# Modulated two-layer mixer and feed-forward block using nested Winograd products

A Trainium2 kernel in Tile, and a series of changes to it. Each change is traced through the code, then its result is given.

The kernel processes 8 blocks of 512 tokens: a first loop runs `norm1`, `ssm1`, `ssm2` and `norm2` per block and stores the residual in `x1_d` and the transposed normalised rows in `turned_d`, and a second loop runs `ff1` and `ff2` on pairs of blocks. Matrix products are split by Winograd's seven-product scheme, with operand sums formed partly in place and partial results carried in eight PSUM banks. Most SBUF is seven fixed regions such as `fw2_r` and `ring_r`, cut into views by KB offsets, so one byte range serves several purposes over time. Every operation is first recorded by `plan.add`, which derives dependencies from the cells it reads and writes in the order of the code. `plan.order` then simulates the engines and sorts operations by start, and the last loop of `kernel_body` emits them in that order; the framework adds the semaphores from the emitted accesses.

## The inputs

The reference program's inputs, by name, type and shape:

~~~text
x: float32 [2, 2048, 512]
cond_1024: float32 [2, 512]
L0_cond_ada_w: float32 [512, 3072]
L0_cond_ada_b: float32 [3072]
L0_cond_ssm_w1: float32 [512, 512]
L0_cond_ssm_b1: float32 [512]
L0_cond_ssm_w2: float32 [512, 512]
L0_cond_ssm_b2: float32 [512]
L0_cond_ff_w1: float32 [512, 1024]
L0_cond_ff_b1: float32 [1024]
L0_cond_ff_w2: float32 [1024, 512]
L0_cond_ff_b2: float32 [512]
~~~

## The kernel

This version passes the check below.

~~~python
from contextlib import ExitStack
import numpy as np
import concourse.bass as bass
import concourse.tile as tile
from concourse import mybir
from concourse._compat import with_exitstack
from concourse.masks import make_identity
F32 = mybir.dt.float32
AF = mybir.ActivationFunctionType
ALU = mybir.AluOpType
EPS = 1e-06
class Op:
    __slots__ = ("n", "engs", "fn", "cost", "lat", "shared", "size", "deps", "succ", "late", "on", "start", "end", "note", "ins")
class Plan:
    HOP = 70.0
    ISSUE, FLIGHT, LANDING, RATE = 640.0, 1300.0, 700.0, 330.0
    BULK, SOON = 1 << 17, 25000.0
    AHEAD = 2500.0
    def __init__(self, nc):
        self.nc = nc
        self.engines = {"p": nc.tensor, "v": nc.vector, "a": nc.scalar, "g": nc.gpsimd, "s": nc.sync}
        self.ops, self.wrote, self.read, self.known = [], {}, {}, {}
        self.stage = ""
    def cells(self, ap):
        name, space = ap.tensor.name, str(ap.space)
        if bass.MemoryType.PSUM in space:
            return (name,)
        key = (name, ap.offset, tuple(map(tuple, ap.ap)))
        if key in self.known:
            return self.known[key]
        dims = [tuple(d) for d in ap.ap]
        if bass.MemoryType.DRAM in space:
            first, unit, groups = ap.offset, 128, (0,)
        else:
            pitch, rows = dims[0]
            row, first = divmod(ap.offset, pitch)
            unit, groups = 4 if pitch < 2048 else 32, range(row // 32, (row + rows - 1) // 32 + 1)
            dims = dims[1:]
        at = np.array([first])
        for stride, count in dims:
            if stride and count > 1:
                at = (at[:, None] + stride * np.arange(count)[None, :]).ravel()
        found = tuple((name, g, int(c)) for c in np.unique(at // unit) for g in groups)
        self.known[key] = found
        return found
    def add(self, engs, fn, outs, ins, cost, lat, shared="", size=0, note=""):
        op = Op()
        op.n, op.engs, op.fn, op.cost, op.lat, op.shared, op.size = len(self.ops), engs, fn, cost, lat, shared, size
        op.deps, op.succ, op.note = set(), [], note or self.stage
        for ap in ins:
            for c in self.cells(ap):
                if c in self.wrote:
                    op.deps.add(self.wrote[c])
                self.read.setdefault(c, []).append(op.n)
        for ap in outs:
            for c in self.cells(ap):
                if c in self.wrote:
                    op.deps.add(self.wrote[c])
                op.deps.update(self.read.pop(c, ()))
                self.wrote[c] = op.n
        op.deps.discard(op.n)
        self.ops.append(op)
        return op
    def order(self):
        ops = self.ops
        for op in ops:
            if op.engs == "p":
                op.deps = {d for d in op.deps if ops[d].engs != "p"}
            for d in op.deps:
                ops[d].succ.append(op.n)
        t, due = 0.0, {}
        for op in ops:
            if op.engs == "p":
                due[op.n] = t
                t += op.cost["p"]
        for _ in range(2):
            for op in reversed(ops):
                late = due.get(op.n, 1e9)
                for s in op.succ:
                    late = min(late, ops[s].late - self.HOP - min(op.lat.values()) - op.size / self.RATE)
                op.late = late
            self.simulate()
            wait = self.anchor.start - due[self.anchor.n]
            due = {n: t + wait for n, t in due.items()}
        return sorted(ops, key=lambda op: (op.start, op.n))
    def simulate(self):
        ops, hop = self.ops, self.HOP
        left, ready = [len(op.deps) for op in ops], [0.0] * len(ops)
        free = dict.fromkeys("pvags", 0.0)
        self.lock, pipe = 0.0, dict.fromkeys("as", 0.0)
        tensor = [op for op in ops if op.engs == "p"]
        at, pools, found = 0, {e: [] for e in "vags"}, {}
        done = [False] * len(ops)
        def enter(op):
            if op.size > self.BULK and op.engs == "s" and op.late < 1e8:
                ready[op.n] = max(ready[op.n], op.late - self.SOON)
            for e in op.engs:
                if e != "p":
                    pools[e].append(op)
                    found.pop(e, None)
        def choose(e):
            pool = pools[e]
            if not pool:
                return None
            now = max(free[e], min(ready[op.n] for op in pool))
            can = [op for op in pool if ready[op.n] <= now]
            def rank(op):
                return op.late + (self.AHEAD if e == "v" and len(op.engs) > 1 else 0.0), op.n
            op = min(can, key=rank)
            if e in op.shared and self.lock > now:
                other = [o for o in can if e not in o.shared and now + o.cost[e] <= self.lock + 150]
                if other:
                    op = min(other, key=rank)
            end = now + op.cost[e]
            for u in pool:
                if now < ready[u.n] < end and u.late < min(end, op.late):
                    return (max(ready[u.n], self.lock if e in u.shared else 0.0), u)
            return (max(now, self.lock) if e in op.shared else now, op)
        for op in ops:
            if not op.deps:
                enter(op)
        count = len(ops)
        while count:
            best = None
            if at < len(tensor) and not left[tensor[at].n]:
                best = (max(free["p"], ready[tensor[at].n]), -1.0, "p", tensor[at])
            for e in "avgs":
                if e not in found:
                    found[e] = choose(e)
                c = found[e]
                if c and (best is None or (c[0], c[1].late) < best[:2]):
                    best = (c[0], c[1].late, e, c[1])
            start, _, e, op = best
            op.on, op.start = e, start
            free[e] = start + op.cost[e]
            if op.size:
                pipe[e] = max(start + self.FLIGHT, pipe[e]) + op.size / self.RATE
                op.end = pipe[e] + self.LANDING
            else:
                op.end = start + op.lat[e]
            if e in op.shared:
                self.lock = start + op.cost[e]
                found.clear()
            if e == "p":
                at += 1
            else:
                for x in op.engs:
                    pools[x].remove(op)
                    found.pop(x, None)
            count -= 1
            for s in op.succ:
                o = ops[s]
                gap = 0.0 if o.engs == e and not op.size else hop
                ready[s] = max(ready[s], op.end + gap)
                left[s] -= 1
                if not left[s] and o.engs != "p":
                    enter(o)
@with_exitstack
def kernel_body(
    ctx: ExitStack,
    tc: tile.TileContext,
    x: bass.AP,
    cond: bass.AP,
    ada_w: bass.AP,
    ada_b: bass.AP,
    w1: bass.AP,
    b1: bass.AP,
    w2: bass.AP,
    b2: bass.AP,
    fw1: bass.AP,
    fb1: bass.AP,
    fw2: bass.AP,
    fb2: bass.AP,
    out: bass.AP,
):
    nc = tc.nc
    P = 128
    B, N, D = x.shape
    H = fw1.shape[1]
    KD, KH = D // P, H // P
    C = 4
    TB = C * P
    HT = TB // 2
    NBLK = B * N // TB
    PER_B = N // TB
    G = 32
    SOON = tuple(range(NBLK))
    M = P // G
    W = 2 * P
    const = ctx.enter_context(tc.tile_pool(name="const", bufs=1))
    dram = ctx.enter_context(tc.tile_pool(name="dram", bufs=1, space=bass.MemoryType.DRAM))
    psum = ctx.enter_context(tc.tile_pool(name="psum", bufs=1, space=bass.MemoryType.PSUM))
    ctx.enter_context(tc.manual_schedule())
    plan = Plan(nc)
    x_blk = x.flatten_outer_dims().rearrange("(i p c) d -> i p c d", p=P, c=C)
    out_blk = out.flatten_outer_dims().rearrange("(i p c) d -> i p c d", p=P, c=C)
    def cols(ap):
        n = 1
        for d in ap.shape[1:]:
            n *= d
        return n
    def in_psum(*aps):
        return any(bass.MemoryType.PSUM in str(a.space) for a in aps)
    def tt(e, o, a, b, f):
        n, ps = cols(o), in_psum(a, b)
        cost = {"v": n / 0.96 + 70, "g": 2.12 * n + 145}
        plan.add(
            e,
            lambda E: E.tensor_tensor(o, a, b, f),
            [o],
            [a, b],
            cost,
            {"v": cost["v"] + 85, "g": cost["g"] + 45},
            "g" if ps else "vg",
        )
    def small(e, fn, o, ins, cost=None):
        cost = cost or {"v": 110, "g": 210}[e]
        plan.add(e, fn, [o], ins, {e: cost}, {e: cost + 75}, "g")
    def act(o, a, func, bias=0.0, scale=1.0):
        n = cols(o)
        ptrs = [p for p in (bias, scale) if not isinstance(p, float)]
        cost = n / 1.4 + (155, 215, 340)[len(ptrs)]
        plan.add(
            "a",
            lambda E: E.activation(o, a, func, bias=bias, scale=scale),
            [o],
            [a] + ptrs,
            {"a": cost},
            {"a": cost + 90},
        )
    def copy(o, a):
        cost = cols(o) / 1.4 + 150
        plan.add("a", lambda E: E.copy(o, a), [o], [a], {"a": cost}, {"a": cost + 60})
    def mm(o, lhsT, rhs, start, stop, at=None):
        n = cols(rhs)
        if at is None:
            cost = {128: 223.0, 256: 431.6, 512: 853.0}.get(n, 2 * (n / 1.2 + 3))
            kw = {}
        else:
            cost, kw = 68.0, {"tile_position": at}
        plan.add(
            "p",
            lambda E: E.matmul(o, lhsT, rhs, start=start, stop=stop, skip_group_check=True, **kw),
            [o],
            [lhsT, rhs],
            {"p": cost},
            {"p": cost + 165},
        )
    def turn_by_pe(o, a, identity, start, stop):
        plan.add(
            "p",
            lambda E: E.matmul(o, a, identity, start=start, stop=stop, is_transpose=True, skip_group_check=True),
            [o],
            [a, identity],
            {"p": 120.0},
            {"p": 290.0},
        )
    def dma(o, a, q="s"):
        size = max(cols(o.unsqueeze(0)), 1) * 4
        outs = [o] if o.tensor.name in scratch else []
        ins = [a] if a.tensor.name in scratch else []
        plan.add(q, lambda E: E.dma_start(out=o, in_=a), outs, ins, {q: plan.ISSUE}, {q: 2000.0}, size=size)
    def memset(o, value):
        cost = cols(o) * 0.5 + 150
        plan.add("g", lambda E: E.memset(o, value), [o], [], {"g": cost}, {"g": cost + 50}, "g")
    scratch = set()
    def region(name, kb):
        t = const.tile([P, kb * 256], F32, tag=name, name=name)
        scratch.add(t.tensor.name)
        return t
    def kept(name, *shape):
        t = const.tile([P, *shape], F32, tag=name, name=name)
        scratch.add(t.tensor.name)
        return t
    def far(name, *shape):
        t = dram.tile(list(shape), F32, tag=name, name=name)
        scratch.add(t.tensor.name)
        return t
    def kb(t, at, n):
        return t[:, at * 256 : (at + n) * 256]
    def cut(t, form, **sizes):
        return t.rearrange(form, **sizes)
    turned_r, ring_r, hidden_r = region("turned", 28), region("ring", 27), region("hidden", 32)
    near_r, far_r, rows_r = region("near", 27), region("far", 27), region("rows", 16)
    fw2_r = region("fw2", 43)
    banks = []
    for n in range(8):
        t = psum.tile([P, 2 * HT], F32, tag=f"bank{n}", name=f"bank{n}")
        scratch.add(t.tensor.name)
        banks.append(t)
    def pair(bank):
        return cut(banks[bank], "p (j t) -> p j t", j=2)
    x1_d = [far(f"x1_{i}", P, C, D) for i in range(NBLK)]
    turned_d = {i: far(f"turned_{i}", P, C, D) for i in SOON}
    fw1_d = far("fw1_parts", 7, P, 7, W)
    gates_d = {g: far(f"gates_{g}", B, D) for g in (2, 5)}
    slots = [kb(far_r, 16, 8), kb(ring_r, 14, 8), kb(rows_r, 0, 8), kb(rows_r, 8, 8), kb(fw2_r, 34, 8)]
    xs = [cut(slots[i % 5], "p (c d) -> p c d", c=C) for i in range(NBLK)]
    turned = [cut(kb(turned_r, 8 * (i % 2), 8), "p (a r) -> p a r", a=C) for i in range(NBLK)]
    turned_s = [
        cut(kb(turned_r, 16 + 6 * (i % 2), 6), "p (s a k r) -> p s a k r", s=3, a=C, k=2) for i in range(NBLK)
    ]
    w1_t = cut(kb(ring_r, 0, 8), "p (k d) -> p k d", k=KD)
    w1_s = cut(kb(ring_r, 8, 6), "p (s k d) -> p s k d", s=3, k=2)
    w2_t = [cut(kb(near_r, at, 8), "p (k d) -> p k d", k=KD) for at in (0, 14)]
    w2_s = cut(kb(near_r, 8, 6), "p (s k d) -> p s k d", s=3, k=2)
    hA = [cut(kb(hidden_r, 8 * (i % 2), 8), "p (k t) -> p k t", k=KD) for i in range(NBLK)]
    hA_s = [cut(kb(hidden_r, 16 + 6 * (i % 2), 6), "p (s k t) -> p s k t", s=3, k=2) for i in range(NBLK)]
    blocks = [kb(far_r, 8 * n, 8) for n in range(2)]
    ada_t = [cut(kb(fw2_r, 8 * g, 8), "p (k n) -> p k n", k=KD) for g in range(5)]
    ada_t.append(ada_t[0])
    rows_t = fw2_r[:, 40 * 256 : 40 * 256 + P]
    picks = cut(kb(fw2_r, 41, 2), "p (m q) -> p m q", m=M)
    ident = kb(far_r, 24, 1)[:, :P]
    silu = cut(kb(far_r, 24, 1)[:, P:], "p (k g) -> p k g", k=KD)
    gate_b = {g: kb(hidden_r, 28, 1)[:, n * P : (n + 1) * P] for n, g in enumerate((2, 5))}
    gate_rows = {g: kb(hidden_r, 29, 1)[:, n * P : (n + 1) * P] for n, g in enumerate((2, 5))}
    gb2 = [kb(ring_r, 22, 2), kb(ring_r, 24, 2)]
    gate_sb = kb(near_r, 22, 2)
    gb5 = [kept(f"gb5_{b}", D) for b in range(B)]
    leaf_row = kept("leaf_row", 3, P)
    cols_t = kept("cols", 64)
    mods = {g: kept(f"mod_{g}", KD, B) for g in (0, 1, 3, 4)}
    half_t = kept("half", C)
    marks = [kept(f"marks_{n}", 60) for n in range(4)]
    R_COND, R_ADA = 0, B * KD
    R_B1 = R_ADA + ada_w.shape[1] // P
    R_FB1 = R_B1 + KD
    ROWS = R_FB1 + KH
    b1T, fb1T = cols_t[:, R_B1:R_FB1], cols_t[:, R_FB1:ROWS]
    def thirds(t):
        return [t[:, n] for n in range(3)]
    def first(q, s, e="vg", cuts=1):
        parts(e, s[0], q["21"], q["22"], ALU.add, cuts)
        parts(e, s[1], s[0], q["11"], ALU.subtract, cuts)
        parts(e, q["21"], q["11"], q["21"], ALU.subtract, cuts)
        parts(e, s[2], q["12"], s[1], ALU.subtract, cuts)
        return {"P1": q["11"], "P2": q["12"], "P3": s[2], "P4": q["22"], "P5": s[0], "P6": s[1], "P7": q["21"]}
    def second(q, s, e="vg", cuts=1):
        parts(e, s[0], q["12"], q["11"], ALU.subtract, cuts)
        parts(e, s[1], q["22"], s[0], ALU.subtract, cuts)
        parts(e, q["12"], q["22"], q["12"], ALU.subtract, cuts)
        parts(e, s[2], q["21"], s[1], ALU.subtract, cuts)
        return {"P1": q["11"], "P2": q["21"], "P3": q["22"], "P4": s[2], "P5": s[0], "P6": s[1], "P7": q["12"]}
    def parts(e, o, a, b, f, cuts):
        n = o.shape[1] // cuts
        for r in [slice(c * n, (c + 1) * n) for c in range(cuts)]:
            tt(e, o[:, r], a[:, r], b[:, r], f)
    CARRIED = ("P1", "P5", "P6", "P2", "P7", "P3", "P4")
    def load_x(i, pieces=1, xs=xs):
        for s in range(pieces):
            c = slice(s * C // pieces, (s + 1) * C // pieces)
            dma(xs[i][:, c], x_blk[i][:, c])
    def load_ada(g):
        dma(ada_t[g], ada_w[:, g * D : (g + 1) * D].rearrange("(k p) n -> p k n", p=P))
    def load_w(t, w, q="s"):
        dma(t, w.rearrange("(k p) n -> p k n", p=P), q)
    def load_row(t, row):
        dma(t, row.unsqueeze(0).to_broadcast([P, row.shape[-1]]))
    def rows_of(g, bank):
        plan.stage = f"rows {g}"
        pa = banks[bank]
        w = cut(ada_t[g], "p k (n m q) -> p k m n q", n=KD, q=G)
        for k in range(KD):
            for m in range(M):
                mm(pa[m * G : (m + 1) * G, :P], silu[:, k, :], w[:, k, m], k == 0, k == KD - 1, (0, m * G))
        return pa
    def modulation(g, bank):
        pa = rows_of(g, bank)
        o, a = pa[:, P : 2 * P], pa[:, :P]
        plan.add("v", lambda E: E.transpose(o, a), [o], [a], {"v": 210}, {"v": 290})
        src = cut(o, "p (n q) -> p n q", n=KD)[:, :, :B]
        bias = cols_t[:, R_ADA + g * KD : R_ADA + (g + 1) * KD].unsqueeze(2).to_broadcast([P, KD, B])
        small("v", lambda E: E.tensor_tensor(mods[g], src, bias, ALU.add), mods[g], [src, bias])
    def gate_rows_of(g, bank):
        pa = rows_of(g, bank)
        tt("v", gate_rows[g], pa[:, :P], gate_b[g], ALU.add)
        to = gates_d[g].rearrange("b (n m q) -> m b n q", n=KD, q=G)
        for m in range(M):
            dma(to[m], cut(gate_rows[g][m * G : m * G + B, :], "p (n q) -> p n q", n=KD))
    def first_gate(bank):
        for m in range(M):
            mm(cut(banks[bank], "p (n m q) -> p m n q", n=KD, q=G)[:, m], picks[:, m, :], gate_rows[2], True, True)
        return banks[bank]
    def gate(g, b, bank):
        if (g, b) == (2, 0):
            return first_gate(bank)
        load_row(gate_sb, gates_d[g][b])
        if bank is None:
            return gate_sb
        copy(banks[bank], gate_sb)
        return banks[bank]
    def gate_bias(t, g_ps, row):
        load_row(t, row)
        tt("v", t, g_ps, t, ALU.mult)
        tt("vg", t[:, D // 2 :], t[:, D // 2 :], t[:, : D // 2], ALU.subtract)
    norms = [0]
    def stats(xt):
        t = marks[norms[0] % 4]
        norms[0] += 1
        mv = cut(t[:, :8], "p (c two) -> p c two", c=C)
        for c in range(C):
            st, src, dst = t[:, 8 + 6 * c : 14 + 6 * c], xt[:, c, :], mv[:, c, :]
            plan.add("v", lambda E, st=st, src=src: E.bn_stats(st, src), [st], [src], {"v": 694}, {"v": 680})
            plan.add("v", lambda E, st=st, dst=dst: E.bn_aggr(dst, st), [dst], [st], {"v": 100}, {"v": 182})
        return t, mv
    def scales(t, mv, v="g"):
        ve, r, e, rstd, nmr = [t[:, 32 + C * n : 32 + C * (n + 1)] for n in range(5)]
        var, mean = mv[:, :, 1], mv[:, :, 0]
        small("g", lambda E: E.tensor_scalar(ve, var, 1.0, EPS, ALU.mult, ALU.add), ve, [var])
        small("g", lambda E: E.tensor_tensor(r, ve, half_t, ALU.pow), r, [ve, half_t], 1090)
        if v == "v":
            small(v, lambda E: E.tensor_tensor(e, r, ve, ALU.mult), e, [r, ve])
            small(v, lambda E: E.scalar_tensor_tensor(e, e, -0.5, r, ALU.mult, ALU.mult), e, [e, r])
            small(v, lambda E: E.scalar_tensor_tensor(rstd, e, 1.5, r, ALU.add, ALU.mult), rstd, [e, r])
            small(v, lambda E: E.scalar_tensor_tensor(nmr, mean, -1.0, rstd, ALU.mult, ALU.mult), nmr, [mean, rstd])
        else:
            small(v, lambda E: E.tensor_tensor(e, r, r, ALU.mult), e, [r])
            small(v, lambda E: E.tensor_tensor(e, e, ve, ALU.mult), e, [e, ve])
            small(v, lambda E: E.tensor_scalar(e, e, -0.5, 1.5, ALU.mult, ALU.add), e, [e])
            small(v, lambda E: E.tensor_tensor(rstd, r, e, ALU.mult), rstd, [r, e])
            small(v, lambda E: E.tensor_tensor(nmr, mean, rstd, ALU.mult), nmr, [mean, rstd])
            small(v, lambda E: E.tensor_scalar(nmr, nmr, -1.0, None, ALU.mult), nmr, [nmr])
        return rstd, nmr
    def normal(o, xt, c, rstd, nmr, e="a"):
        dst, src, b, s = o[:, c, :], xt[:, c, :], nmr[:, c : c + 1], rstd[:, c : c + 1]
        if e == "a":
            act(dst, src, AF.Identity, b, s)
        else:
            plan.add(
                "v",
                lambda E: E.tensor_scalar(dst, src, s, b, ALU.mult, ALU.add),
                [dst],
                [src, b, s],
                {"v": 560},
                {"v": 640},
            )
    def turn(bl, src, c):
        o = cut(bl, "p (m k c q) -> p k m c q", m=C, k=KD, c=C)[:, :, :, c, :]
        a = cut(src[:, c, :], "p (k m q) -> p k m q", k=KD, m=C)
        plan.add("v", lambda E: E.transpose(o, a), [o], [a], {"v": 636}, {"v": 705})
    def modulate(t, k, which, b):
        o = t[:, :, k * P : (k + 1) * P]
        act(o, o, AF.Identity, mods[which][:, k, b : b + 1], mods[which + 1][:, k, b : b + 1])
    turns = [0]
    def next_blocks():
        turns[0] += 1
        return blocks[turns[0] % 2]
    def norm1_sums(i):
        h = cut(turned[i], "p a (k h r) -> p a k h r", k=KD, h=2)
        lo, hi = h[:, :, :2], h[:, :, 2:]
        q = {"11": lo[:, :, :, 0], "12": lo[:, :, :, 1], "21": hi[:, :, :, 0], "22": hi[:, :, :, 1]}
        return second(q, thirds(turned_s[i]))
    def normed(src, dst, bl, queues="s"):
        t, mv = stats(src)
        rstd, nmr = scales(t, mv)
        for c in range(C):
            normal(dst, src, c, rstd, nmr)
            turn(bl, dst, c)
        return cut(bl, "p (m r) -> p m r", m=C)
    def move(to, bl, queues="s"):
        for a in range(C):
            for m in range(C):
                dma(to[m * G : (m + 1) * G, a, :], bl[a * G : (a + 1) * G, m, :], queues[m % len(queues)])
    def norm1(i, queues="s"):
        plan.stage = f"norm1 {i}"
        load_x(i)
        move(turned[i], normed(xs[i], turned[i], next_blocks()), queues)
        for k in range(KD):
            modulate(turned[i], k, 0, i // PER_B)
        return norm1_sums(i)
    def norm2(i):
        plan.stage = f"norm2 {i}"
        bl = normed(xs[i], xs[i], next_blocks())
        for m in range(C):
            dma(turned_d[i][m * G : (m + 1) * G].rearrange("q a r -> a q r"), bl[:, m, :])
    stages = [0]
    def bank_set():
        stages[0] += 1
        return (dict(y=0, x=3, v=4), dict(y=5, x=6, v=7))[stages[0] % 2]
    def product(bank, p, lhs, rhs, kdim, fresh, n=HT):
        for j in range(2):
            for k in range(kdim):
                mm(
                    pair(bank)[:, j, :],
                    lhs(j, k),
                    rhs(j, k),
                    fresh and j == 0 and k == 0,
                    p in ("P2", "P3", "P4") and k == kdim - 1,
                )
    BANK = {"P1": "y", "P6": "y", "P7": "y", "P4": "y", "P2": "x", "P5": "v", "P3": "v"}
    PLAIN = ("P1", "P2", "P6", "P5", "P7", "P3", "P4")
    def ssm1(i, ops, wops):
        plan.stage = f"ssm1 {i}"
        b = bank_set()
        y, xb, v = [pair(b[n]) for n in "yxv"]
        lo, hi = hA[i][:, :2, :], hA[i][:, 2:, :]
        s1, u2, s5 = lo[:, :, :HT], lo[:, :, HT:], hi[:, :, HT:]
        for n, p in enumerate(CARRIED):
            product(
                b[BANK[p]],
                p,
                lambda j, k: wops[p][:, k, j * P : (j + 1) * P],
                lambda j, k: cut(ops[p][:, :, k, :], "p a (c q) -> p c a q", q=G),
                KD // 2,
                p in ("P1", "P5"),
            )
            if p == "P1":
                copy(xb, y)
            elif p == "P5":
                for j in range(2):
                    act(s5[:, j], v[:, j], AF.Identity, b1T[:, 2 + j : 3 + j])
            elif p == "P6":
                for j in range(2):
                    act(u2[:, j], y[:, j], AF.Identity, b1T[:, j : j + 1])
            elif p == "P2":
                for j in range(2):
                    act(s1[:, j], xb[:, j], AF.Gelu, b1T[:, j : j + 1])
            elif p == "P7":
                tt("v", s5, y, s5, ALU.add)
                act(s5, s5, AF.Gelu)
            elif p == "P3":
                tt("v", u2, v, u2, ALU.add)
                act(u2, u2, AF.Gelu)
            else:
                for j in range(2):
                    act(hi[:, j, :HT], y[:, j], AF.Gelu, b1T[:, 2 + j : 3 + j])
        q = {"11": lo[:, :, :HT], "12": hi[:, :, :HT], "21": lo[:, :, HT:], "22": hi[:, :, HT:]}
        return first(q, thirds(hA_s[i]))
    def seed(bank, row, part):
        half = row[:, part * (D // 2) : (part + 1) * (D // 2)]
        copy(pair(bank), half.unsqueeze(1).to_broadcast([P, 2, HT]))
    def ssm2(i, ops, wops, order=CARRIED):
        plan.stage = f"ssm2 {i}"
        b = bank_set()
        row = gb2[i // PER_B]
        seed(b["y"], row, 0)
        seed(b["v"], row, 1)
        xt, F = xs[i], D // 2
        q = {"P2": xt[:, 0:2, :F], "P6": xt[:, 0:2, F:], "P3": xt[:, 0:2, F:], "P4": xt[:, 2:4, :F]}
        q["P1"], q["P5"] = q["P2"], xt[:, 2:4, F:]
        q["P7"] = q["P5"]
        for p in order:
            product(
                b[BANK[p]],
                p,
                lambda j, k: ops[p][:, k, j * P : (j + 1) * P],
                lambda j, k: wops[p][:, k, :],
                KD // 2,
                p == "P2" and order is PLAIN,
            )
            if p == "P1" and order is CARRIED:
                copy(pair(b["x"]), pair(b["y"]))
            else:
                tt("v", q[p], pair(b[BANK[p]]), q[p], ALU.add)
        for h in range(2):
            dma(x1_d[i][:, 2 * h : 2 * h + 2], xt[:, 2 * h : 2 * h + 2])
    def quarters_of_second(w, K):
        lo, hi = w[:, : K // 2], w[:, K // 2 :]
        F = D // 2
        return {"11": lo[:, :, :F], "12": lo[:, :, F:], "21": hi[:, :, :F], "22": hi[:, :, F:]}
    def weight2(b, bank):
        plan.stage = f"weight2 {b}"
        t = w2_t[b]
        load_w(t, w2)
        g = gate(2, b, bank)
        gate_bias(gb2[b], g, b2)
        for k in range(KD):
            tt("v", t[:, k, :], t[:, k, :], g, ALU.mult)
        return second(quarters_of_second(t, KD), thirds(w2_s), cuts=1)
    def outer_quarters(t):
        lo, hi = t[:, :2], t[:, 2:]
        return {"11": lo[:, :, : H // 2], "12": hi[:, :, : H // 2], "21": lo[:, :, H // 2 :], "22": hi[:, :, H // 2 :]}
    FW1_AT = {"P1": 0, "P7": 1, "P2": 2, "P4": 3, "P5": 4, "P6": 5, "P3": 6}
    OUTER = ("P1", "P2", "P6", "P7", "P4", "P3", "P5")
    def weight_fw1():
        plan.stage = "weight_fw1"
        t = cut(kb(fw2_r, 0, 16), "p (k h) -> p k h", k=KD)
        s = cut(kb(fw2_r, 16, 12), "p (s k h) -> p s k h", s=3, k=2)
        load_w(t, fw1)
        outer = first(outer_quarters(t), thirds(s), cuts=2)
        for n, p in enumerate(OUTER):
            w = outer[p]
            q = {f"{r + 1}{c + 1}": w[:, c, r * W : (r + 1) * W] for r in range(2) for c in range(2)}
            s_in = cut(kb(fw2_r, 28 + 3 * (n % 2), 3), "p (s h) -> p s h", s=3)
            first(q, thirds(s_in))
            first_four = cut(w, "p c (r h) -> p c r h", r=2)
            dma(fw1_d[n, :, :4].rearrange("p (c r) h -> p c r h", c=2), first_four)
            dma(fw1_d[n, :, 4:], s_in)
    fw2_t = cut(kb(fw2_r, 0, 16), "p (k d) -> p k d", k=KH)
    fw2_s = cut(kb(fw2_r, 16, 12), "p (s k d) -> p s k d", s=3, k=KH // 2)
    fw2_l = cut(kb(fw2_r, 28, 15), "p (a s k d) -> p a s k d", a=5, s=3, k=2)
    def fw2_operands(make):
        first_level = lambda q, s, **kw: second(q, s, **kw) if make else second_names(q, s)
        wops = first_level(quarters_of_second(fw2_t, KH), thirds(fw2_s), cuts=2)
        pair_t = cut(kb(fw2_r, 28, 6), "p (s k q d) -> p s k q d", s=3, k=2, q=2)
        def views(w):
            v = cut(w, "p (h k) (q e d) -> p h k q e d", h=2, e=2, d=P)
            return {f"{h + 1}{e + 1}": v[:, h, :, :, e, :] for h in range(2) for e in range(2)}
        o23 = first_level(views(fw2_t[:, KH // 2 :, :]), thirds(pair_t))
        leaves = {p: {n: v[:, :, j, :] for n, v in o23.items()} for j, p in enumerate(("P2", "P3"))}
        lo12 = fw2_t[:, : KH // 2, D // 2 :]
        for j, (p, w) in enumerate((("P4", fw2_s[:, 2]), ("P5", fw2_s[:, 0]), ("P7", lo12))):
            q = {n: v[:, :, 0, :] for n, v in views(w).items()}
            leaves[p] = first_level(q, thirds(fw2_l[:, 2 + j]))
        return wops, leaves
    def second_names(q, s, **kw):
        return {"P1": q["11"], "P2": q["21"], "P3": q["22"], "P4": s[2], "P5": s[0], "P6": s[1], "P7": q["12"]}
    def weight_fw2(b, bank):
        plan.stage = f"weight_fw2 {b}"
        src = fw2.rearrange("(o n t p) d -> n o p t d", o=2, n=2, p=P)
        for n in range(2):
            for o in range(2):
                dma(fw2_t[:, 4 * n + 2 * o : 4 * n + 2 * o + 2], src[n, o])
        g = gate(5, b, bank)
        gate_bias(gb5[b], g, fb2)
        for k in range(KH):
            tt("v" if bank else "vg", fw2_t[:, k, :], fw2_t[:, k, :], g, ALU.mult)
        return fw2_operands(True)
    turned2 = [cut(kb(turned_r, 8 * n, 8), "p (a r) -> p a r", a=C) for n in range(2)]
    outer_s = cut(kb(turned_r, 16, 12), "p (s a r) -> p s a r", s=3, a=C)
    inner_s = [cut(kb(ring_r, 21 + 3 * n, 3), "p (s a r) -> p s a r", s=3, a=C) for n in range(2)]
    ring = [cut(kb(ring_r, 7 * n, 7), "p (f h) -> p f h", f=7) for n in range(3)]
    hC = cut(kb(hidden_r, 0, 32), "p (b n m t) -> p b n m t", b=2, n=2, m=4)
    x1_t = [cut(kb(rows_r, 8 * n, 8), "p (c d) -> p c d", c=C) for n in range(2)]
    sums_r = (near_r, far_r)
    Y_AT, X_AT, V_AT = (2, 0, 5, 1, 2, 0, 5), (3, 6), (4, 7)
    rounds = [0]
    def normed2(i):
        plan.stage = f"tokens {i}"
        t = turned2[i % 2]
        if i in SOON:
            dma(t, turned_d[i])
        else:
            dma(t, x1_d[i])
            move(t, normed(t, t, kb(far_r, 0, 8)))
        for k in range(KD):
            modulate(t, k, 3, i // PER_B)
    def tokens(s):
        plan.stage = f"tokens {s}"
        q = {}
        for n in range(2):
            i = 2 * s + n
            if i in SOON:
                normed2(i)
            q[f"1{n + 1}"], q[f"2{n + 1}"] = turned2[n][:, :, :W], turned2[n][:, :, W:]
        return second(q, thirds(outer_s), cuts=2)
    def ff1(s):
        plan.stage = f"ff1 {s}"
        ops = tokens(s)
        plan.stage = f"ff1 {s}"
        inner, slot = {}, {}
        def prepare(n):
            w = ops[OUTER[n]]
            q = {f"{k + 1}{h + 1}": w[:, :, k * P + h * 64 : k * P + h * 64 + 64] for k in range(2) for h in range(2)}
            inner[n] = second(q, thirds(inner_s[n % 2]))
            slot[n] = ring[(7 * s + n) % 3]
            dma(slot[n], fw1_d[n])
        def place(blk, o, quad):
            n, h = int(quad[0]) - 1, int(quad[1]) - 1
            return hC[:, blk, n, 2 * o : 2 * o + 2, h * HT : (h + 1) * HT]
        def both(quad):
            n, h = int(quad[0]) - 1, int(quad[1]) - 1
            return hC[:, 1, n, :, h * HT : (h + 1) * HT]
        def gelu(blk, o):
            for n in range(2):
                for t in range(2):
                    h = hC[:, blk, n, 2 * o + t, :]
                    m = 4 * o + 2 * n + t
                    act(h, h, AF.Gelu_apprx_tanh, fb1T[:, m : m + 1])
        QUAD = {"P2": "11", "P5": "22", "P6": "12", "P7": "22", "P3": "12", "P4": "21"}
        def leaf(n, j):
            p, f = OUTER[n], CARRIED[j]
            bank = {"y": Y_AT[n], "x": X_AT[n % 2], "v": V_AT[n % 2]}
            t = pair(bank[BANK[f]])
            src = cut(inner[n][f], "p a (c q) -> p c a q", q=G)
            for h in range(2):
                mm(t[:, h, :], slot[n][:, FW1_AT[f], h * P : (h + 1) * P], src, f in ("P1", "P5") and h == 0, f in ("P2", "P3", "P4"))
            if f == "P1":
                copy(pair(bank["x"]), t)
                return
            quad = QUAD[f]
            new = f not in ("P7", "P3")
            a11, a12, a21, a22 = [place(blk, o, quad) for o in range(2) for blk in range(2)]
            if p == "P1":
                if new:
                    copy(a12, t)
                else:
                    tt("v", a12, t, a12, ALU.add)
            elif p == "P2":
                tt("v", a11, t, a12 if new else a11, ALU.add)
            elif p == "P6":
                tt("v", a12, t, a12, ALU.add)
            elif p == "P7":
                tt("v", a21, t, a12 if new else a21, ALU.add)
                if f in ("P2", "P7", "P3", "P4"):
                    copy(a22, a21)
            elif p == "P4":
                tt("v", a21, t, a21, ALU.add)
            elif p == "P5":
                d = cut(both(quad), "p (o t) c -> p o t c", o=2)
                tt("v", d, t.unsqueeze(1).to_broadcast([P, 2, 2, HT]), d, ALU.add)
            else:
                tt("v", a12, t, a12, ALU.add)
            if f == "P4":
                if p == "P2":
                    gelu(0, 0)
                elif p == "P4":
                    gelu(0, 1)
                elif p == "P5":
                    gelu(1, 0)
                    gelu(1, 1)
        for at in range(7 * 6 + 2 * 6 + 1):
            for n in range(7):
                if at == 7 * n:
                    prepare(n)
                if at >= 7 * n and (at - 7 * n) % 2 == 0 and (at - 7 * n) // 2 < 7:
                    leaf(n, (at - 7 * n) // 2)
    LEAVES = ("P1", "P2", "P6", "P5", "P7", "P3", "P4")
    LEAF_AT = {"P1": (0, 0), "P2": (0, 0), "P6": (0, 1), "P5": (1, 1), "P7": (1, 1), "P3": (0, 1), "P4": (1, 0)}
    Y_SEED, V_SEED = 2, 1
    ROOMS = {("P23", "y"): 0, ("P23", "x"): 3, ("P23", "v"): 4, ("P4", "y"): 5, ("P4", "x"): 6, ("P4", "v"): 7}
    def ff2(s, blk, wops, leaf_wops):
        plan.stage = f"ff2 {2 * s + blk}"
        i = 2 * s + blk
        last = i + 1 == NBLK
        xt, F = x1_t[blk], D // 2
        dma(xt, x1_d[i])
        row = gb5[i // PER_B]
        lo, hi = hC[:, blk, 0], hC[:, blk, 1]
        sums = cut(kb(sums_r[blk], 0, 12), "p (g s k t) -> p g s k t", g=2, s=3, k=2)
        hops = {}
        for g in range(2):
            r = slice(2 * g, 2 * g + 2)
            q = {"11": lo[:, r, :HT], "12": hi[:, r, :HT], "21": lo[:, r, HT:], "22": hi[:, r, HT:]}
            hops[g] = first(q, thirds(sums[:, g]))
        WL = 2 * P
        leaf_r = kb(sums_r[blk], 12, 15)
        r24, r35 = leaf_r[:, : 6 * WL], leaf_r[:, 6 * WL : 12 * WL]
        r7 = [leaf_r[:, (12 + n) * WL : (13 + n) * WL] for n in range(3)]
        hi_v = cut(hi, "p (g k) (q e t) -> p g k q e t", g=2, q=2, e=2)
        lo_v = cut(lo, "p (g k) (q e t) -> p g k q e t", g=2, q=2, e=2)
        eg = [(e, g, f"{e + 1}{g + 1}") for e in range(2) for g in range(2)]
        q24 = {n: hi_v[:, g, :, :, e, :] for e, g, n in eg}
        q35 = {n: sums[:, g, 0:3:2, :, e * P : (e + 1) * P] for e, g, n in eg}
        q7 = {n: lo_v[:, g, :, 1, e, :] for e, g, n in eg}
        o24 = first(q24, thirds(cut(r24, "p (s k q t) -> p s k q t", s=3, k=2, q=2)))
        o35 = first(q35, thirds(cut(r35, "p (s n k t) -> p s n k t", s=3, n=2, k=2)))
        o7 = first(q7, [cut(r, "p (k t) -> p k t", k=2) for r in r7])
        leaves = {
            "P2": {n: o[:, :, 0, :] for n, o in o24.items()},
            "P4": {n: o[:, :, 1, :] for n, o in o24.items()},
            "P3": {n: o[:, 1] for n, o in o35.items()},
            "P5": {n: o[:, 0] for n, o in o35.items()},
            "P7": o7,
        }
        seed(Y_SEED, row, 0)
        copy(banks[V_SEED][:, :P], row[:, F : F + P])
        tt("vg", leaf_row[:, 2], row[:, F + P :], row[:, F : F + P], ALU.subtract)
        quad_v = cut(banks[ROOMS["P4", "v"]], "p (n d) -> p n d", d=P)
        copy(quad_v[:, :3, :], leaf_row)
        X = cut(xt, "p (h t) (q e d) -> p h t q e d", h=2, q=2, e=2)
        def plain(p):
            for j in range(2):
                for k in range(KH // 2):
                    mm(
                        pair(Y_SEED)[:, j, :],
                        hops[k // 2][p][:, k % 2, j * P : (j + 1) * P],
                        wops[p][:, k, :],
                        False,
                        k == KH // 2 - 1,
                    )
        rooms = {n: cut(banks[b], "p (n d) -> p n d", d=P) for n, b in ROOMS.items()}
        seeded = cut(banks[V_SEED], "p (n d) -> p n d", d=P)
        where = {("P2", b): ("P23", 0) for b in "yxv"} | {("P3", b): ("P23", 1) for b in "yxv"}
        where |= {("P4", b): ("P4", 0) for b in "yxv"} | {("P7", b): ("P4", 1) for b in "yxv"}
        where |= {("P5", "v"): ("P4", 2), ("P5", "x"): ("P4", 2)}
        started = {("P4", "v")}
        def leaf(p, f):
            b = BANK[f]
            if (p, b) == ("P5", "y"):
                o, fresh = seeded[:, 0], False
            else:
                room, n = where[p, b]
                o, fresh = rooms[room, b][:, n], (room, b) not in started
                started.add((room, b))
            for k in range(2):
                mm(o, leaves[p][f][:, k, :], leaf_wops[p][f][:, k, :], fresh and k == 0, f in ("P2", "P3", "P4") and k == 1)
            return o
        def add(d, a):
            if a.shape != d.shape:
                a = a.unsqueeze(1).to_broadcast(list(d.shape))
            tt("v", d, a, d, ALU.add)
        plain("P1")
        add(xt[:, 0:2, :F], pair(Y_SEED))
        for r, f in enumerate(LEAVES):
            t, e = LEAF_AT[f]
            on = ("P4", "P7", "P2", "P3", "P5") if last and r == 6 else ("P2", "P3", "P5", "P4", "P7")
            done = {p: leaf(p, f) for p in on}
            if r == 0:
                copy(rooms["P23", "x"][:, :2], rooms["P23", "y"][:, :2])
                copy(rooms["P4", "x"][:, :2], rooms["P4", "y"][:, :2])
                copy(rooms["P4", "x"][:, 2], seeded[:, 0])
                started.update({("P23", "x"), ("P4", "x")})
                plain("P6")
                continue
            dests = {
                "P3": (X[:, 0, t, :, e, :], rooms["P23", BANK[f]][:, :2, :]),
                "P5": (X[:, :, t, 1, e, :], done["P5"]),
                "P4": (X[:, 1, t, 0, e, :], done["P4"]),
                "P7": (X[:, 1, t, :, e, :], done["P7"]),
            }
            for p in on:
                if p in dests:
                    add(*dests[p])
            if r == 1:
                add(xt[:, 0:2, F:], pair(Y_SEED))
            if r == 2:
                d = cut(xt[:, 2:4, :], "p t (q d) -> p t q d", q=2)
                tt("v", d, pair(Y_SEED).unsqueeze(2).to_broadcast([P, 2, 2, F]), d, ALU.add)
            if last and r >= 4:
                for row_t in (t, 2 + t):
                    if f == "P3":
                        dma(out_blk[i][:, row_t, :], xt[:, row_t, :])
                    else:
                        cs = slice(e * P, (e + 1) * P)
                        dma(
                            out_blk[i][:, row_t].rearrange("p (q d) -> p q d", q=2)[:, :, cs],
                            cut(xt[:, row_t], "p (q d) -> p q d", q=2)[:, :, cs],
                        )
        if not last:
            for h in range(2):
                dma(out_blk[i][:, 2 * h : 2 * h + 2], xt[:, 2 * h : 2 * h + 2])
    def small_loads():
        for r0, r1, src in (
            (R_COND, R_ADA, cond.rearrange("b (k p) -> (b k) p", p=P)),
            (R_ADA, R_B1, ada_b.rearrange("(k p) -> k p", p=P)),
            (R_B1, R_FB1, b1.rearrange("(k p) -> k p", p=P)),
            (R_FB1, ROWS, fb1.rearrange("(k p) -> k p", p=P)),
        ):
            dma(rows_t[r0:r1, :], src, "a")
    def load_gate_b(g):
        for m in range(M):
            row = ada_b[g * D : (g + 1) * D].rearrange("(n m q) -> m n q", n=KD, q=G)[m]
            dma(
                cut(gate_b[g][m * G : m * G + B, :], "p (n q) -> p n q", n=KD),
                row.unsqueeze(0).to_broadcast([B, KD, G]),
            )
    small_loads()
    plan.add("g", lambda E: make_identity(nc, ident), [ident], [], {"g": 700}, {"g": 800}, "g")
    load_x(0, 2)
    load_ada(0)
    load_ada(1)
    load_w(w1_t, w1)
    load_ada(2)
    memset(half_t, -0.5)
    memset(silu, 0.0)
    act(marks[0][:, 52:56], half_t, AF.Silu)
    for g in (2, 5):
        memset(gate_b[g], 0.0)
    memset(leaf_row, 0.0)
    def warm(on, width):
        for bank in on:
            mm(
                cut(banks[bank], "p (c q) -> p c q", c=C)[:, :width],
                ident,
                ident.unsqueeze(1).to_broadcast([P, width, P]),
                True,
                True,
            )
    warm((0, 3, 4, 6), C)
    turn_by_pe(banks[1][:, :ROWS], rows_t[:ROWS, :], ident[:ROWS, :ROWS], True, True)
    warm((6,), C)
    warm((7,), 1)
    t0, mv0 = stats(xs[0])
    plan.add("v", lambda E: E.tensor_copy(cols_t[:, :ROWS], banks[1][:, :ROWS]), [cols_t[:, :ROWS]], [banks[1][:, :ROWS]], {"v": 130}, {"v": 200})
    act(
        cut(silu[:, :, :B], "p k b -> p b k"),
        cut(cols_t[:, R_COND:R_ADA], "p (b k) -> p b k", b=B),
        AF.Silu,
    )
    for g in (1, 4):
        rows_g = cols_t[:, R_ADA + g * KD : R_ADA + (g + 1) * KD]
        small("v", lambda E, r=rows_g: E.tensor_scalar(r, r, 1.0, None, ALU.add), rows_g, [rows_g])
    pick = cut(ident, "p (m q) -> p m q", q=G)[:, :, :1].to_broadcast([P, M, P])
    plan.add("v", lambda E: E.tensor_copy(picks, pick), [picks], [ident], {"v": 560}, {"v": 640})
    rstd0, nmr0 = scales(t0, mv0, "v")
    w1q = {"11": w1_t[:, :2, : D // 2], "12": w1_t[:, 2:, : D // 2], "21": w1_t[:, :2, D // 2 :], "22": w1_t[:, 2:, D // 2 :]}
    modulation(0, 1)
    warm((7,) * 3, 2)
    xn = cut(blocks[1], "p (c d) -> p c d", c=C)
    for c in range(C):
        normal(xn, xs[0], c, rstd0, nmr0, "av"[c % 2])
    modulation(1, 2)
    for k in range(KD):
        bank = (5, 7, 1, 2)[k]
        for c in range(C):
            turn_by_pe(banks[bank][:, c * P : (c + 1) * P], xn[:, c, k * P : (k + 1) * P], ident, c == 0, c == C - 1)
        o = turned[0][:, :, k * P : (k + 1) * P].rearrange("p a (c q) -> p a c q", c=C)
        a = cut(banks[bank], "p (c a q) -> p a c q", c=C, a=C)
        shift, scale = mods[0][:, k, :1], mods[1][:, k, :1]
        if k % 2:
            plan.add(
                "v",
                lambda E, o=o, a=a, scale=scale, shift=shift: E.tensor_scalar(o, a, scale, shift, ALU.mult, ALU.add),
                [o],
                [a, scale, shift],
                {"v": 600},
                {"v": 690},
            )
        else:
            act(o, a, AF.Identity, shift, scale)
    w1_ops = first(w1q, thirds(w1_s), "g")
    tok = {0: norm1_sums(0)}
    load_gate_b(2)
    tok[1] = norm1(1, "sa")
    anchor = len(plan.ops)
    hid = {0: ssm1(0, tok[0], w1_ops)}
    plan.anchor = plan.ops[anchor]
    gate_rows_of(2, 1)
    w2_ops = weight2(0, 2)
    load_ada(3)
    load_ada(4)
    load_gate_b(5)
    modulation(3, 1)
    tok[2] = norm1(2, "sa")
    ssm2(0, hid[0], w2_ops, PLAIN)
    norm2(0)
    load_ada(5)
    modulation(4, 2)
    hid[1] = ssm1(1, tok[1], w1_ops)
    tok[3] = norm1(3)
    gate_rows_of(5, 1)
    hid[2] = ssm1(2, tok[2], w1_ops)
    weight_fw1()
    for i in range(1, NBLK):
        if i + 3 < NBLK:
            tok[i + 3] = norm1(i + 3)
        ssm2(i, hid[i], w2_ops)
        if i in SOON:
            norm2(i)
        if i == 4:
            ff = weight_fw2(0, 1)
        if i + 1 == PER_B:
            w2_ops = weight2(1, 1)
        if i + 2 < NBLK:
            hid[i + 2] = ssm1(i + 2, tok[i + 2], w1_ops)
    for s in range(NBLK // 2):
        if 2 * s == PER_B:
            ff = weight_fw2(1, None)
        ff1(s)
        if 2 * s + 2 < NBLK and 2 * s + 2 not in SOON:
            normed2(2 * s + 2)
        for blk in range(2):
            ff2(s, blk, *ff)
    for op in plan.order():
        op.fn(plan.engines[op.on])
_INS = [
    "x",
    "cond_1024",
    "L0_cond_ada_w",
    "L0_cond_ada_b",
    "L0_cond_ssm_w1",
    "L0_cond_ssm_b1",
    "L0_cond_ssm_w2",
    "L0_cond_ssm_b2",
    "L0_cond_ff_w1",
    "L0_cond_ff_b1",
    "L0_cond_ff_w2",
    "L0_cond_ff_b2",
]
_OUTS = [((2, 2048, 512), "float32")]
def kernel(**inputs):
    import numpy as _np
    import concourse.bacc as _bacc
    import concourse.tile as _tile
    from concourse import mybir as _mybir
    from concourse.bass_utils import run_bass_kernel_spmd as _run
    nc = _bacc.Bacc("TRN2", target_bir_lowering=False, num_devices=1)
    arrays, args = {}, []
    for name in _INS:
        a = _np.ascontiguousarray(inputs[name])
        arrays[f"in_{name}_dram"] = a
        args.append(
            nc.dram_tensor(
                f"in_{name}_dram", a.shape, _mybir.dt.from_np(a.dtype), kind="ExternalInput"
            ).ap()
        )
    for i, (shape, dtype) in enumerate(_OUTS):
        dt = _mybir.dt.from_np(_np.dtype(dtype))
        args.append(nc.dram_tensor(f"out_{i}_dram", shape, dt, kind="ExternalOutput").ap())
    with _tile.TileContext(nc) as tc:
        kernel_body(tc, *args)
    r = _run(nc, [arrays], core_ids=[0])
    got = tuple(r.results[0][f"out_{i}_dram"] for i in range(len(_OUTS)))
    return got[0]
~~~

## The check

Each version is built for the chip and then run in the instruction-level simulator with its race detector on. The run must end, and the outputs must be finite and agree with the reference within bounds. A version can fail by a data race (a PSUM bank conflict among them), a semaphore race, a deadlock, NaN or inf, wrong values, a read of memory that it has not written, or a refusal by the build. The simulator fills memory that was never written with NaN and refuses most reads of bytes that still belong to an earlier tile. Tile gives a tile its slot at its first write; tiles of one tag take their slots in the order in which the code first writes them, while other ready work may be reordered; a deadlock over slots is found when the kernel is built.

## Change 1, to the kernel above

~~~diff
--- before.py
+++ after.py
@@ -10,7 +10,7 @@
 ALU = mybir.AluOpType
 EPS = 1e-06
 class Op:
-    __slots__ = ("n", "engs", "fn", "cost", "lat", "shared", "size", "deps", "succ", "late", "on", "start", "end", "note", "ins")
+    __slots__ = ("n", "engs", "fn", "cost", "lat", "shared", "size", "lead", "deps", "succ", "late", "on", "start", "end", "note", "ins")
 class Plan:
     HOP = 70.0
     ISSUE, FLIGHT, LANDING, RATE = 640.0, 1300.0, 700.0, 330.0
@@ -43,10 +43,10 @@
         found = tuple((name, g, int(c)) for c in np.unique(at // unit) for g in groups)
         self.known[key] = found
         return found
-    def add(self, engs, fn, outs, ins, cost, lat, shared="", size=0, note=""):
+    def add(self, engs, fn, outs, ins, cost, lat, shared="", size=0, lead=0.0):
         op = Op()
         op.n, op.engs, op.fn, op.cost, op.lat, op.shared, op.size = len(self.ops), engs, fn, cost, lat, shared, size
-        op.deps, op.succ, op.note = set(), [], note or self.stage
+        op.deps, op.succ, op.note, op.lead = set(), [], self.stage, lead or self.SOON
         for ap in ins:
             for c in self.cells(ap):
                 if c in self.wrote:
@@ -255,11 +255,11 @@
             {"p": 120.0},
             {"p": 290.0},
         )
-    def dma(o, a, q="s"):
+    def dma(o, a, q="s", lead=0.0):
         size = max(cols(o.unsqueeze(0)), 1) * 4
         outs = [o] if o.tensor.name in scratch else []
         ins = [a] if a.tensor.name in scratch else []
-        plan.add(q, lambda E: E.dma_start(out=o, in_=a), outs, ins, {q: plan.ISSUE}, {q: 2000.0}, size=size)
+        plan.add(q, lambda E: E.dma_start(out=o, in_=a), outs, ins, {q: plan.ISSUE}, {q: 2000.0}, size=size, lead=lead)
     def memset(o, value):
         cost = cols(o) * 0.5 + 150
         plan.add("g", lambda E: E.memset(o, value), [o], [], {"g": cost}, {"g": cost + 50}, "g")
@@ -353,8 +353,8 @@
             dma(xs[i][:, c], x_blk[i][:, c])
     def load_ada(g):
         dma(ada_t[g], ada_w[:, g * D : (g + 1) * D].rearrange("(k p) n -> p k n", p=P))
-    def load_w(t, w, q="s"):
-        dma(t, w.rearrange("(k p) n -> p k n", p=P), q)
+    def load_w(t, w, lead=0.0):
+        dma(t, w.rearrange("(k p) n -> p k n", p=P), lead=lead)
     def load_row(t, row):
         dma(t, row.unsqueeze(0).to_broadcast([P, row.shape[-1]]))
     def rows_of(g, bank):
@@ -472,8 +472,8 @@
     def norm2(i):
         plan.stage = f"norm2 {i}"
         bl = normed(xs[i], xs[i], next_blocks())
-        for m in range(C):
-            dma(turned_d[i][m * G : (m + 1) * G].rearrange("q a r -> a q r"), bl[:, m, :])
+        for a in range(C):
+            dma(turned_d[i][:, a].rearrange("(m q) r -> q m r", m=C), bl[a * G : (a + 1) * G])
     stages = [0]
     def bank_set():
         stages[0] += 1
@@ -577,7 +577,7 @@
         plan.stage = "weight_fw1"
         t = cut(kb(fw2_r, 0, 16), "p (k h) -> p k h", k=KD)
         s = cut(kb(fw2_r, 16, 12), "p (s k h) -> p s k h", s=3, k=2)
-        load_w(t, fw1)
+        load_w(t, fw1, lead=130000.0)
         outer = first(outer_quarters(t), thirds(s), cuts=2)
         for n, p in enumerate(OUTER):
             w = outer[p]
@@ -611,7 +611,7 @@
         src = fw2.rearrange("(o n t p) d -> n o p t d", o=2, n=2, p=P)
         for n in range(2):
             for o in range(2):
-                dma(fw2_t[:, 4 * n + 2 * o : 4 * n + 2 * o + 2], src[n, o])
+                dma(fw2_t[:, 4 * n + 2 * o : 4 * n + 2 * o + 2], src[n, o], lead=100000.0)
         g = gate(5, b, bank)
         gate_bias(gb5[b], g, fb2)
         for k in range(KH):
~~~

The change gives every planned operation a `lead` field, passes large leads for the `fw1` and `fw2` loads, and makes `norm2` store by source row group `a` instead of by `m`. Two things are to be checked: whether each new `norm2` DMA puts `bl[a * G + q, m, r]` at `turned_d[i][m * G + q, a, r]`, and whether every caller of `plan.add`, `dma` and `load_w` fits the new signatures.

`bl` is cut as `"p (m r) -> p m r"` from 8 KB, so it is 128 partitions by 4 by 512. For one `a`, `turned_d[i][:, a]` is 128 by 512, and `"(m q) r -> q m r"` turns it into 32 by 4 by 512, the shape of `bl[a * G : (a + 1) * G]`. Entry (q, m, r) lands in row m * 32 + q of group `a`; four DMAs write each element of the buffer once. The source takes its 32 partitions from dim 0 and its later dims stay inside the row, as the Trainium skill's page "DMA: Bandwidth & Descriptors" requires of an SBUF side. `cells` makes each store follow the transposes that wrote its partition group, and `dma(t, turned_d[i])` in `normed2` depends on all four.

No call of `plan.add` passes `note`. `load_w` is called with two positional arguments, plus `lead` for `fw1`, and `move` and `small_loads` still pass the queue third to `dma`. `"lead"` stands in `__slots__`, and `enter` still subtracts `self.SOON`, so the stored leads alter no start.

Verdict: it passes the check.

Result: the version passed the check.

## Change 2, on top of change 1

~~~diff
--- before.py
+++ after.py
@@ -13,9 +13,9 @@
     __slots__ = ("n", "engs", "fn", "cost", "lat", "shared", "size", "lead", "deps", "succ", "late", "on", "start", "end", "note", "ins")
 class Plan:
     HOP = 70.0
-    ISSUE, FLIGHT, LANDING, RATE = 640.0, 1300.0, 700.0, 330.0
-    BULK, SOON = 1 << 17, 25000.0
-    AHEAD = 2500.0
+    ISSUE, FLIGHT, LANDING, RATE, BACKLOG = 640.0, 1300.0, 700.0, 370.0, 4000.0
+    LITTLE = 1 << 15
+    AHEAD, SLACK = 2500.0, 150.0
     def __init__(self, nc):
         self.nc = nc
         self.engines = {"p": nc.tensor, "v": nc.vector, "a": nc.scalar, "g": nc.gpsimd, "s": nc.sync}
@@ -46,7 +46,7 @@
     def add(self, engs, fn, outs, ins, cost, lat, shared="", size=0, lead=0.0):
         op = Op()
         op.n, op.engs, op.fn, op.cost, op.lat, op.shared, op.size = len(self.ops), engs, fn, cost, lat, shared, size
-        op.deps, op.succ, op.note, op.lead = set(), [], self.stage, lead or self.SOON
+        op.deps, op.succ, op.note, op.lead = set(), [], self.stage, lead
         for ap in ins:
             for c in self.cells(ap):
                 if c in self.wrote:
@@ -87,13 +87,13 @@
         ops, hop = self.ops, self.HOP
         left, ready = [len(op.deps) for op in ops], [0.0] * len(ops)
         free = dict.fromkeys("pvags", 0.0)
-        self.lock, pipe = 0.0, dict.fromkeys("as", 0.0)
+        self.lock, pipe = 0.0, 0.0
         tensor = [op for op in ops if op.engs == "p"]
         at, pools, found = 0, {e: [] for e in "vags"}, {}
         done = [False] * len(ops)
         def enter(op):
-            if op.size > self.BULK and op.engs == "s" and op.late < 1e8:
-                ready[op.n] = max(ready[op.n], op.late - self.SOON)
+            if op.lead and op.late < 1e8:
+                ready[op.n] = max(ready[op.n], op.late - op.lead)
             for e in op.engs:
                 if e != "p":
                     pools[e].append(op)
@@ -102,20 +102,19 @@
             pool = pools[e]
             if not pool:
                 return None
-            now = max(free[e], min(ready[op.n] for op in pool))
-            can = [op for op in pool if ready[op.n] <= now]
+            at = {}
+            for op in pool:
+                wait = self.lock if e in op.shared else pipe - self.BACKLOG if op.size > self.LITTLE else 0.0
+                at[op.n] = max(free[e], ready[op.n], wait)
+            now = min(at.values())
             def rank(op):
                 return op.late + (self.AHEAD if e == "v" and len(op.engs) > 1 else 0.0), op.n
-            op = min(can, key=rank)
-            if e in op.shared and self.lock > now:
-                other = [o for o in can if e not in o.shared and now + o.cost[e] <= self.lock + 150]
-                if other:
-                    op = min(other, key=rank)
+            op = min((op for op in pool if at[op.n] <= now), key=rank)
             end = now + op.cost[e]
-            for u in pool:
-                if now < ready[u.n] < end and u.late < min(end, op.late):
-                    return (max(ready[u.n], self.lock if e in u.shared else 0.0), u)
-            return (max(now, self.lock) if e in op.shared else now, op)
+            soon = [u for u in pool if now < at[u.n] < end - self.SLACK and u.late < min(end, op.late)]
+            if soon:
+                op = min(soon, key=lambda u: (at[u.n], u.n))
+            return at[op.n], op
         for op in ops:
             if not op.deps:
                 enter(op)
@@ -133,9 +132,10 @@
             start, _, e, op = best
             op.on, op.start = e, start
             free[e] = start + op.cost[e]
-            if op.size:
-                pipe[e] = max(start + self.FLIGHT, pipe[e]) + op.size / self.RATE
-                op.end = pipe[e] + self.LANDING
+            if op.size > self.LITTLE:
+                pipe = max(start + self.FLIGHT, pipe) + op.size / self.RATE
+                op.end = pipe + self.LANDING
+                found.pop("a", None), found.pop("s", None)
             else:
                 op.end = start + op.lat[e]
             if e in op.shared:
@@ -255,11 +255,11 @@
             {"p": 120.0},
             {"p": 290.0},
         )
-    def dma(o, a, q="s", lead=0.0):
+    def dma(o, a, q="s", lead=0.0, lat=2000.0):
         size = max(cols(o.unsqueeze(0)), 1) * 4
         outs = [o] if o.tensor.name in scratch else []
         ins = [a] if a.tensor.name in scratch else []
-        plan.add(q, lambda E: E.dma_start(out=o, in_=a), outs, ins, {q: plan.ISSUE}, {q: 2000.0}, size=size, lead=lead)
+        plan.add(q, lambda E: E.dma_start(out=o, in_=a), outs, ins, {q: plan.ISSUE}, {q: 2000.0}, size=size)
     def memset(o, value):
         cost = cols(o) * 0.5 + 150
         plan.add("g", lambda E: E.memset(o, value), [o], [], {"g": cost}, {"g": cost + 50}, "g")
@@ -461,7 +461,8 @@
     def move(to, bl, queues="s"):
         for a in range(C):
             for m in range(C):
-                dma(to[m * G : (m + 1) * G, a, :], bl[a * G : (a + 1) * G, m, :], queues[m % len(queues)])
+                q = queues[m % len(queues)]
+                dma(to[m * G : (m + 1) * G, a, :], bl[a * G : (a + 1) * G, m, :], q, lat=2000.0 + 16 * plan.ISSUE / len(queues))
     def norm1(i, queues="s"):
         plan.stage = f"norm1 {i}"
         load_x(i)
@@ -572,7 +573,7 @@
         lo, hi = t[:, :2], t[:, 2:]
         return {"11": lo[:, :, : H // 2], "12": hi[:, :, : H // 2], "21": lo[:, :, H // 2 :], "22": hi[:, :, H // 2 :]}
     FW1_AT = {"P1": 0, "P7": 1, "P2": 2, "P4": 3, "P5": 4, "P6": 5, "P3": 6}
-    OUTER = ("P1", "P2", "P6", "P7", "P4", "P3", "P5")
+    OUTER = ("P1", "P2", "P6", "P7", "P4", "P5", "P3")
     def weight_fw1():
         plan.stage = "weight_fw1"
         t = cut(kb(fw2_r, 0, 16), "p (k h) -> p k h", k=KD)
@@ -708,8 +709,9 @@
                 elif p == "P4":
                     gelu(0, 1)
                 elif p == "P5":
+                    gelu(1, 1)
+                elif p == "P3":
                     gelu(1, 0)
-                    gelu(1, 1)
         for at in range(7 * 6 + 2 * 6 + 1):
             for n in range(7):
                 if at == 7 * n:
@@ -923,7 +925,7 @@
     load_ada(4)
     load_gate_b(5)
     modulation(3, 1)
-    tok[2] = norm1(2, "sa")
+    tok[2] = norm1(2)
     ssm2(0, hid[0], w2_ops, PLAIN)
     norm2(0)
     load_ada(5)
~~~

The change models DMA traffic in `Plan` as one pipe with a backlog limit, swaps "P5" and "P3" in `OUTER`, moves `gelu` calls, and issues `norm1(2)` on one queue. Two things are to be checked: whether every `hC` quarter has received all its products when its `gelu` runs, and whether `choose` and `simulate` still start each operation only after its dependencies end.

`leaf(n, j)` is planned at step 7n + 2j. "P5" is now n = 5, steps 35 to 47, and "P3" is n = 6, steps 42 to 54. Quarter `a22` receives `copy(a22, a21)` from "P7" by step 33 and then only the "P5" sums, the first at step 37, so `gelu(1, 1)` after step 47 finds it whole. "P3" adds only into `a12`, which `gelu(1, 0)` reads after step 54, when "P5" and "P3" are both in. `fw1_d[n]` is written and read under the same `OUTER` index.

`choose` sets `at[op.n] = max(free[e], ready[op.n], wait)` and returns that value, so no start precedes `ready`. An operation enters a pool only when `left` is 0, and `ready` is at least each predecessor's `op.end`, which exceeds its start by a latency or by `FLIGHT` and `LANDING`. Sorting by start thus keeps every edge. Dropped edges between matmuls are covered by the in-order `tensor` list; the Trainium skill's page "TensorE: Matmul & The Clock Gate" states that matmuls complete in program order.

Verdict: it passes the check.

Result: the version passed the check.

## Change 3, to the kernel above

~~~diff
--- before.py
+++ after.py
@@ -933,14 +933,13 @@
     gate_rows_of(5, 1)
     hid[2] = ssm1(2, tok[2], w1_ops)
     weight_fw1()
+    ff = weight_fw2(0, 2)
     for i in range(1, NBLK):
         if i + 3 < NBLK:
             tok[i + 3] = norm1(i + 3)
         ssm2(i, hid[i], w2_ops)
         if i in SOON:
             norm2(i)
-        if i == 4:
-            ff = weight_fw2(0, 1)
         if i + 1 == PER_B:
             w2_ops = weight2(1, 1)
         if i + 2 < NBLK:
@@ -955,6 +954,7 @@
             ff2(s, blk, *ff)
     for op in plan.order():
         op.fn(plan.engines[op.on])
+    kernel_body.plan = plan
 _INS = [
     "x",
     "cond_1024",
~~~

The change builds the first batch's `fw2` operands right after `weight_fw1`, before the block loop, with bank 2 for the gate, and stores `plan` on `kernel_body`. Two things are to be checked: whether the leaves in `fw2_l` share no live bytes with `xs[4]` at `kb(fw2_r, 34, 8)` until `ff2` reads them, and whether bank 2 and `gate_sb` are free when `gate(5, 0, 2)` fills them.

`xs[4]` takes `slots[4]`, KB 34 to 42 of `fw2_r`. `fw2_l` spans KB 28 to 43 in five pieces of 3 KB, and `thirds(fw2_l[:, 2 + j])` puts sums for "P4" at 34 to 37, for "P5" at 37 to 40 and for "P7" at 40 to 43. `weight_fw2(0, 2)` is planned before the loop, and at i = 1 `tok[i + 3] = norm1(i + 3)` plans `load_x(4)`. `add` finds the leaf writers in `self.wrote`, so the load is ordered after them and replaces eight of those nine 1 KB sums. `ssm2(4)` and `norm2(4)` then rewrite the same bytes.

Bank 2 was last used by `modulation(4, 2)`, planned earlier, and `bank_set` never names it. `gate_sb`, KB 22 to 24 of `near_r`, has no earlier user, because `gate(2, 0, 2)` returns `first_gate`.

The matmuls on these eight sums, which `ff2` reads as `leaf_wops[p][f]`, depend on the last writer, which is `normal` in `norm2(4)`. Operands are rebuilt only at s = 2, so blocks 0 to 3, all of batch 0, multiply by normalised tokens instead of weights.

Verdict: it gives wrong values.

Result: the version gave wrong values.

~~~text
output 0 (2, 2048, 512): relative error 3.847e+01 (under 2e-2 is asked for); farthest at (0, 1920, 456): -584.25390625 for 0.1675845980644226
~~~

## Change 4, to the kernel above

~~~diff
--- before.py
+++ after.py
@@ -294,8 +294,8 @@
     turned_d = {i: far(f"turned_{i}", P, C, D) for i in SOON}
     fw1_d = far("fw1_parts", 7, P, 7, W)
     gates_d = {g: far(f"gates_{g}", B, D) for g in (2, 5)}
-    slots = [kb(far_r, 16, 8), kb(ring_r, 14, 8), kb(rows_r, 0, 8), kb(rows_r, 8, 8), kb(fw2_r, 34, 8)]
-    xs = [cut(slots[i % 5], "p (c d) -> p c d", c=C) for i in range(NBLK)]
+    slots = [kb(far_r, 16, 8), kb(ring_r, 14, 8), kb(rows_r, 0, 8), kb(rows_r, 8, 8)]
+    xs = [cut(slots[i % 4], "p (c d) -> p c d", c=C) for i in range(NBLK)]
     turned = [cut(kb(turned_r, 8 * (i % 2), 8), "p (a r) -> p a r", a=C) for i in range(NBLK)]
     turned_s = [
         cut(kb(turned_r, 16 + 6 * (i % 2), 6), "p (s a k r) -> p s a k r", s=3, a=C, k=2) for i in range(NBLK)
@@ -913,7 +913,7 @@
     w1_ops = first(w1q, thirds(w1_s), "g")
     tok = {0: norm1_sums(0)}
     load_gate_b(2)
-    tok[1] = norm1(1, "sa")
+    tok[1] = norm1(1)
     anchor = len(plan.ops)
     hid = {0: ssm1(0, tok[0], w1_ops)}
     plan.anchor = plan.ops[anchor]
@@ -923,7 +923,7 @@
     load_ada(4)
     load_gate_b(5)
     modulation(3, 1)
-    tok[2] = norm1(2, "sa")
+    tok[2] = norm1(2)
     ssm2(0, hid[0], w2_ops, PLAIN)
     norm2(0)
     load_ada(5)
@@ -933,14 +933,13 @@
     gate_rows_of(5, 1)
     hid[2] = ssm1(2, tok[2], w1_ops)
     weight_fw1()
+    ff = weight_fw2(0, 2)
     for i in range(1, NBLK):
         if i + 3 < NBLK:
             tok[i + 3] = norm1(i + 3)
         ssm2(i, hid[i], w2_ops)
         if i in SOON:
             norm2(i)
-        if i == 4:
-            ff = weight_fw2(0, 1)
         if i + 1 == PER_B:
             w2_ops = weight2(1, 1)
         if i + 2 < NBLK:
@@ -955,6 +954,7 @@
             ff2(s, blk, *ff)
     for op in plan.order():
         op.fn(plan.engines[op.on])
+    kernel_body.plan = plan
 _INS = [
     "x",
     "cond_1024",
~~~

The change drops the `fw2_r` slot so that `xs` cycles through four, runs `weight_fw2(0, 2)` before the block loop, and keeps the `norm1` moves on one queue. Two things are to be checked: whether `xs[i - 1]` is finished with when `norm1(i + 3)` reloads its slot, and whether nothing written between `weight_fw2` and `ff2` touches the operands in `fw2_r`.

Blocks i - 1 and i + 3 now share slot (i - 1) % 4. In iteration i, `norm1(i + 3)` is planned first; `ssm2(i - 1)` and `norm2(i - 1)` stand in the preceding iteration, and for i = 1 `ssm2(0, hid[0], w2_ops, PLAIN)` and `norm2(0)` stand before the loop. The last readers of the old block are the transposes in `turn`. They sit in `self.read` for those cells, so `load_x(i + 3)` takes each as a dependency. The `x1_d` stores come before them, because `normal` in `norm2` overwrites the same cells in place and depends on the stores.

`weight_fw2(0, 2)` fills `fw2_t` at KB 0 to 16, `fw2_s` at 16 to 28 and `fw2_l` at 28 to 43. The other views of `fw2_r` are `ada_t`, `rows_t`, `picks` and the `weight_fw1` buffers, all planned before it. Afterwards the loop writes `far_r`, `ring_r`, `rows_r`, `turned_r` and `hidden_r`; `weight2(1, 1)` writes `near_r`, bank 1 and `gb2`; `ff1` writes `turned_r`, `ring_r` and `hidden_r`; and `ff2` writes `rows_r`, `near_r`, `far_r`, `hidden_r` and `leaf_row`. The operands reach `ff2` intact for s = 0 and 1, and s = 2 rebuilds them. Passing one queue to `move` changes only the issuing engine.

Verdict: it passes the check.

Result: the version passed the check.

## Change 5, to the kernel above

~~~diff
--- before.py
+++ after.py
@@ -294,8 +294,8 @@
     turned_d = {i: far(f"turned_{i}", P, C, D) for i in SOON}
     fw1_d = far("fw1_parts", 7, P, 7, W)
     gates_d = {g: far(f"gates_{g}", B, D) for g in (2, 5)}
-    slots = [kb(far_r, 16, 8), kb(ring_r, 14, 8), kb(rows_r, 0, 8), kb(rows_r, 8, 8), kb(fw2_r, 34, 8)]
-    xs = [cut(slots[i % 5], "p (c d) -> p c d", c=C) for i in range(NBLK)]
+    slots = [kb(far_r, 16, 8), kb(ring_r, 14, 8), kb(rows_r, 0, 8), kb(rows_r, 8, 8)]
+    xs = [cut(slots[i % 4], "p (c d) -> p c d", c=C) for i in range(NBLK)]
     turned = [cut(kb(turned_r, 8 * (i % 2), 8), "p (a r) -> p a r", a=C) for i in range(NBLK)]
     turned_s = [
         cut(kb(turned_r, 16 + 6 * (i % 2), 6), "p (s a k r) -> p s a k r", s=3, a=C, k=2) for i in range(NBLK)
~~~

The change removes the slot at `kb(fw2_r, 34, 8)` and lets the blocks of `xs` cycle through four slots instead of five. Two things are to be checked: whether `ssm2(i - 1)` and `norm2(i - 1)` come before the `load_x(i + 3)` that refills their slot, and whether the bytes of `far_r`, `ring_r` and `rows_r` that blocks 4 to 7 now occupy have no other live user.

With `slots[i % 4]`, block i + 3 refills the slot of block i - 1. Iteration i plans `norm1(i + 3)` at its top, after iteration i - 1 has planned `ssm2(i - 1)` and `norm2(i - 1)`; for i = 1 both calls for block 0 precede the loop. The last reload is `norm1(7)` at i = 4, into the slot of block 3. `add` ties each load to the `turn` transposes that still read the old block, since they are in `self.read` for those cells; the `x1_d` stores come before them, because `normal` in `norm2` overwrites those cells in place and depends on the stores.

Block 4 sits in `far_r` KB 16 to 24, between `blocks` at 0 to 16 and `ident` with `silu` at 24 to 25. Block 5 sits in `ring_r` 14 to 22, between `w1_s`, which ends at 14, and `gb2` from 22. Blocks 6 and 7 fill `rows_r` 0 to 8 and 8 to 16, whose other view is `x1_t`. That view, the `ring` slots, `inner_s` and the `far_r` sums are written by `ff1` and `ff2`, planned after the loop and ordered behind the blocks' readers by the same cells.

Verdict: it passes the check.

Result: the version passed the check.
